# A change to a kernel

A Trainium2 kernel in Tile for eight cores. Each change is traced through the code before it is run; then its result is given, and at the end why.

## The inputs

From the reference program:

~~~python
kernel_name = 'mk_early_fusion_d1_tok_img2048_r4_8fb439'
~~~

The reference program's inputs, by name, type and shape, before any split over the cores:

~~~text
x: bfloat16 [8, 256, 64, 2]
txt: bfloat16 [8, 77, 512]
L0_tok_log_dt: bfloat16 [256]
L0_tok_B_ri: bfloat16 [256, 64, 2]
L0_tok_inv_A_real: bfloat16 [256, 64]
L0_tok_A_imag: bfloat16 [256, 64]
L0_attn_w_qkv: bfloat16 [512, 1536]
L0_attn_w_out: bfloat16 [512, 512]
L0_attn_decay_param: bfloat16 [16]
L0_ffn_w1: bfloat16 [2048, 512]
L0_ffn_b1: bfloat16 [2048]
L0_ffn_gamma: bfloat16 [2048]
L0_ffn_beta: bfloat16 [2048]
L0_ffn_w2: bfloat16 [512, 2048]
L0_ffn_b2: bfloat16 [512]
~~~

## The kernel

This version passes the check below.

~~~python
from concourse import mybir
from concourse.masks import make_identity
ALL = ("core_a", "core_b", "hbm")
F32 = mybir.dt.float32
BF = mybir.dt.bfloat16
H16 = mybir.dt.float16
ACT = mybir.ActivationFunctionType
OP = mybir.AluOpType
AX = mybir.AxisListType
ENG = mybir.EngineType
GROUPS = [list(range(8))]
LN2 = 0.6931471805599453
TILES = ((0, 128), (128, 128), (256, 77))
def input_shard_spec():
    return {
        "x": (None, ALL, None, None),
        "txt": (ALL, None, None),
        "L0_tok_log_dt": (ALL,),
        "L0_tok_B_ri": (ALL, None, None),
        "L0_tok_inv_A_real": (ALL, None),
        "L0_tok_A_imag": (ALL, None),
        "L0_ffn_w1": (ALL, None),
        "L0_ffn_w2": (None, ALL),
    }
def bc(ap, axis, n):
    v = ap.unsqueeze(axis)
    shape = list(v.shape)
    shape[axis] = n
    return v.broadcast_to(shape)
def kernel(tc, ins, outs):
    nc = tc.nc
    with tc.manual_schedule(engines={ENG.PE, ENG.Activation, ENG.DVE, ENG.SP}):
        body(tc, nc, ins, outs[0])
def body(tc, nc, ins, out):
    V, S, P, T = nc.vector, nc.scalar, nc.gpsimd, nc.tensor
    sb_cm = tc.sbuf_pool(name="sb", bufs=1)
    sb = sb_cm.__enter__()
    ps_cm = tc.psum_pool(name="ps", bufs=2)
    ps = ps_cm.__enter__()
    def bank(tag, shape, dt=F32, name="b"):
        return ps.tile(shape, dt, name=name, tag=tag, bufs=1 if tag in "oj" else 2)
    fp_cm = tc.sbuf_pool(name="fp", bufs=1)
    fp = fp_cm.__enter__()
    s1_cm = tc.sbuf_pool(name="s1", bufs=1)
    s1 = s1_cm.__enter__()
    pA = s1.tile([16, 2, 64], BF, name="pA")
    pL = s1.tile([16, 2], BF, name="pL")
    pI = s1.tile([16, 2, 64], BF, name="pI")
    pB = s1.tile([16, 2, 64, 2], BF, name="pB")
    xin = s1.tile([128, 2, 64, 2], BF, name="xin")
    S.dma_start(out=pL[:], in_=ins["L0_tok_log_dt"].rearrange("(h g) -> h g", g=2))
    nc.sync.dma_start(out=pA[:], in_=ins["L0_tok_inv_A_real"].rearrange("(h g) n -> h g n", g=2))
    S.dma_start(out=pI[:], in_=ins["L0_tok_A_imag"].rearrange("(h g) n -> h g n", g=2))
    nc.sync.dma_start(out=pB[:], in_=ins["L0_tok_B_ri"].rearrange("(h g) n r -> h g n r", g=2))
    nc.sync.dma_start(out=xin[:], in_=ins["x"].rearrange("c (h g) n r -> (c h) g n r", g=2))
    w1n = s1.tile([128, 2, 512], BF, name="w1n")
    w2n = s1.tile([128, 4, 256], BF, name="w2n")
    nc.sync.dma_start(out=w1n[:], in_=ins["L0_ffn_w1"].rearrange("(a p) d -> p a d", p=128))
    nc.sync.dma_start(out=w2n[:], in_=ins["L0_ffn_w2"].rearrange("(a p) f -> p a f", p=128))
    txn = s1.tile([77, 512], BF, name="txn")
    nc.sync.dma_start(out=txn[:], in_=ins["txt"].rearrange("b t d -> (b t) d"))
    decr = s1.tile([1, 16], BF, name="decr")
    nc.sync.dma_start(out=decr[:], in_=ins["L0_attn_decay_param"][:].unsqueeze(0))
    wq = sb.tile([128, 4, 1536], BF, name="wq")
    def load_wq(i):
        return nc.sync.dma_start(out=wq[:, i, :], in_=ins["L0_attn_w_qkv"][128 * i:128 * (i + 1), :])
    load_wq(0)
    load_wq(1)
    b1r = sb.tile([128, 2048], BF, name="b1r")
    b2b = sb.tile([128, 512], BF, name="b2b")
    gam = sb.tile([128, 2048], BF, name="gam")
    bet = sb.tile([128, 2048], BF, name="bet")
    wo = sb.tile([128, 4, 512], BF, name="wo")
    S.preload_act_table_set("natural_log_exp_and_others")
    idb = sb.tile([128, 128], BF, name="idb")
    make_identity(nc, idb[:])
    nln2 = s1.tile([128, 1], F32, name="nln2")
    P.memset(nln2[:], -LN2)
    Z = s1.tile([128, 2, 8, 2, 16], F32, name="Z")
    P.memset(Z[:, 0, 0], 1.0)
    P.memset(Z[:, 1, 0], 0.0)
    onesF = s1.tile([128, 128], F32, name="onesF")
    P.memset(onesF[:], 1.0)
    epst = sb.tile([128, 1], F32, name="epst")
    P.memset(epst[:], 1e-5)
    r1536 = sb.tile([128, 1], F32, name="r1536")
    P.memset(r1536[:], 1536.0)
    mhalf = sb.tile([128, 1], F32, name="mhalf")
    P.memset(mhalf[:], -0.5)
    idh = sb.tile([128, 128], H16, name="idh")
    P.tensor_copy(idh[:], idb[:])
    onesD = sb.tile([128, 128], BF, name="onesD")
    P.memset(onesD[:], 1.0 / 512.0)
    ones1 = sb.tile([1, 128], BF, name="ones1")
    P.memset(ones1[:], 1.0)
    sel = sb.tile([128, 28], BF, name="sel")
    P.memset(sel[:], 0.0)
    for q in range(4):
        P.memset(sel[32 * q:32 * q + 32, 12 + q:13 + q], 1.0)
    V.memset(b1r[:], 0.0)
    W = s1.tile([128, 2, 2, 8, 8, 16], BF, name="W")
    V.memset(W[0:64, :, 1].rearrange("p r c i h -> p r (c i h)"), 0.0)
    V.memset(W[64:128, :, 0].rearrange("p r c i h -> p r (c i h)"), 0.0)
    def warm(k):
        jb = bank("j", [128, 512], name="jb")
        for _ in range(k):
            T.matmul(jb[:], idb[:], wq[:, 0, 0:512], start=True, stop=True)
    pLb = s1.tile([16, 2, 64], BF, name="pLb")
    V.tensor_copy(pLb[:], bc(pL[:], 2, 64))
    fA, fL, fI = (t_[:].rearrange("h g n -> h (g n)") for t_ in (pA, pLb, pI))
    fB = pB[:].rearrange("h g n r -> h (g n) r")
    i16 = idb[0:16, 0:16]
    pp1 = bank("a", [128, 2, 16], name="pp1")
    T.matmul(pp1[:, 0], fL, i16, start=True, stop=True)
    T.matmul(pp1[:, 1], fA, i16, start=True, stop=False)
    T.matmul(pp1[:, 1], fL, i16, start=False, stop=True)
    ed = s1.tile([128, 2, 16], F32, name="ed")
    S.activation(ed[:, 1], pp1[:, 1], ACT.Exp, bias=nln2[:])
    S.activation(ed[:, 0], pp1[:, 0], ACT.Exp)
    pp2 = bank("t", [128, 3, 16], BF, name="pp2")
    T.transpose(pp2[:, 0], fI, i16)
    T.transpose(pp2[:, 1], fB[:, :, 0], i16)
    T.transpose(pp2[:, 2], fB[:, :, 1], i16)
    xp = bank("a", [128, 2, 128], BF, name="xp")
    xv = xin[:].rearrange("p g n r -> p (g n) r")
    for r in range(2):
        T.transpose(xp[:, r, :], xv[:, :, r], idb[:])
    ab = s1.tile([128, 2, 16], F32, name="ab")
    S.copy(ab[:], pp2[:, 1:3])
    C = s1.tile([128, 2, 8, 16], F32, name="C")
    S.copy(C[:].rearrange("p r c h -> p (r c h)"), xp[:].rearrange("p r f -> p (r f)"))
    dt = ed[:, 0]
    uz = s1.tile([128, 2, 16], F32, name="uz")
    V.tensor_scalar(uz[:, 0], ed[:, 1], 1.0, None, op0=OP.add, op1=OP.bypass)
    V.scalar_tensor_tensor(uz[:, 1], pp2[:, 0], 0.5, dt, op0=OP.mult, op1=OP.mult)
    sq = s1.tile([128, 2, 16], F32, name="sq")
    V.tensor_tensor(sq[:], uz[:], uz[:], op=OP.mult)
    den = s1.tile([128, 16], F32, name="den")
    V.tensor_tensor(den[:], sq[:, 0], sq[:, 1], op=OP.add)
    V.reciprocal(den[:], den[:])
    t2 = s1.tile([128, 2, 16], F32, name="t2")
    V.scalar_tensor_tensor(t2[:], uz[:], 2.0, bc(den[:], 1, 2), op0=OP.mult, op1=OP.mult)
    V.tensor_scalar(Z[:, 0, 1, 0], t2[:, 0], -1.0, None, op0=OP.add, op1=OP.bypass)
    V.tensor_scalar(Z[:, 1, 1, 0], t2[:, 1], -1.0, None, op0=OP.mult, op1=OP.bypass)
    nsq = [0]
    def csq(o, a):
        nsq[0] += 1
        p0 = s1.tile([128, 2, 16], F32, name=f"sq{nsq[0]}")
        V.tensor_tensor(p0[:], a, a, op=OP.mult)
        V.scalar_tensor_tensor(o[:, 1], a[:, 0], 2.0, a[:, 1], op0=OP.mult, op1=OP.mult)
        V.tensor_tensor(o[:, 0], p0[:, 0], p0[:, 1], op=OP.subtract)
    def cmul(eng, o, a, b, n, m, tag, cj=False):
        p0 = s1.tile([128, 2, n, m], F32, name=f"p0{tag}")
        p1 = s1.tile([128, 2, n, m], F32, name=f"p1{tag}")
        eng.tensor_tensor(p0[:], a, bc(bc(b[:, 0], 1, n), 1, 2), op=OP.mult)
        eng.tensor_tensor(p1[:], a, bc(bc(b[:, 1], 1, n), 1, 2), op=OP.mult)
        o0, o1 = (OP.add, OP.subtract) if cj else (OP.subtract, OP.add)
        eng.tensor_tensor(o[:, 0], p0[:, 0], p1[:, 1], op=o0)
        return eng.tensor_tensor(o[:, 1], p0[:, 1], p1[:, 0], op=o1)
    td = s1.tile([128, 2, 16], F32, name="td")
    P.tensor_tensor(td[:], t2[:], bc(dt, 1, 2), op=OP.mult)
    G = s1.tile([128, 2, 1, 16], F32, name="G")
    cmul(P, G[:], td[:].unsqueeze(2), ab[:], 1, 16, "g")
    Cp = s1.tile([128, 2, 8, 16], BF, name="Cp")
    cp_i = cmul(P, Cp[:], C[:], G[:, :, 0, :], 8, 16, "c")
    asum = s1.tile([128, 2], F32, name="asum")
    junk = s1.tile([128, 1024], BF, name="junk")
    S.activation(junk[:], w1n[:].rearrange("p a d -> p (a d)"), ACT.Abs, accum_out=asum[:, 0:1])
    S.activation(junk[:], w2n[:].rearrange("p a d -> p (a d)"), ACT.Abs, accum_out=asum[:, 1:2])
    psum2 = bank("t", [128, 2], name="psum2")
    T.matmul(psum2[:], onesF[:], asum[:], start=True, stop=True)
    csum = s1.tile([128, 2], F32, name="csum")
    csum_i = S.copy(csum[:], psum2[:])
    tT = sb.tile([128, 4, 77], BF, name="tT")
    ptx = bank("t", [128, 4, 78], BF, name="ptx")
    for i in range(4):
        T.transpose(ptx[:, i, 0:77], txn[:, 128 * i:128 * i + 128], idb[0:77, 0:77])
    S.copy(tT[:], ptx[:, :, 0:77])
    sqt2 = fp.tile([128, 4, 77], BF, name="sqt2")
    S.activation(sqt2[:], tT[:], ACT.Square)
    selT = sb.tile([16, 4, 128], BF, name="selT")
    pselT = bank("t", [16, 4, 128], BF, name="pselT")
    for m in range(4):
        T.transpose(pselT[:, m, :], sel[:, 12 - 4 * m:28 - 4 * m], idb[:])
    S.copy(selT[:], pselT[:])
    pdec = bank("t", [128, 16], name="pdec")
    T.matmul(pdec[:], ones1[:], decr[:], start=True, stop=True)
    dec = sb.tile([128, 4], F32, name="dec")
    for q in range(4):
        S.activation(dec[32 * q:32 * q + 32, :], pdec[32 * q:32 * q + 32, q::4], ACT.Exp, scale=-1.0)
    call = s1.tile([128, 8, 2], F32, name="call")
    with tc.issue_after(cp_i.ins):
        with tc.collective(replica_groups=GROUPS, shared_outs=[call[:]], sems=1, stream="s") as cc:
            (recv,) = cc.sems
            inc = cc.remote_dma_broadcast_einops(call[:], csum[:], remote_sem=recv, repeat="R p f -> S p R f")
            cc.wait_inc(recv, inc, acquire=[call[:]])
            call_send = cc.last_trigger
    for k in (1, 2):
        csq(Z[:, :, 2 * k, 0], Z[:, :, k, 0])
    csq(Z[:, :, 1, 1], Z[:, :, 4, 0])
    for k in (1, 2):
        csq(Z[:, :, 2 * k, 1], Z[:, :, k, 1])
    PP = s1.tile([128, 2, 8, 16], F32, name="PP")
    csq(PP[:, :, 1], Z[:, :, 4, 1])
    Zm = Z[:].rearrange("p r b c h -> p r b (c h)")
    cmul(V, Zm[:, :, 3:4], Zm[:, :, 2:3], Zm[:, :, 1], 1, 32, "z3")
    V.tensor_scalar(dec[:], dec[:], 1.0, None, op0=OP.add, op1=OP.bypass)
    Z16 = s1.tile([128, 2, 8, 2, 16], H16, name="Z16")
    Z16m = Z16[:].rearrange("p r b c h -> p r b (c h)")
    S.copy(Z16[:, :, 0:5].rearrange("p r b c h -> p r (b c h)"), Z[:, :, 0:5].rearrange("p r b c h -> p r (b c h)"))
    cmul(V, Z16m[:, :, 5:8], Zm[:, :, 1:4], Zm[:, :, 4], 3, 32, "z5")
    V.reciprocal(dec[:], dec[:])
    P16 = s1.tile([128, 2, 8, 16], H16, name="P16")
    with tc.issue_after(call_send.ins):
        pa_i = cmul(P, PP[:, :, 2:3], PP[:, :, 1:2], PP[:, :, 1], 1, 16, "pa")
    ld = load_wq(2)
    tc.add_manual_dep(ld.ins, pa_i.ins.name,
                      mybir.DependencyInfo(mybir.DependencyClass.Sync, mybir.DependencyReason.DATA),
                      reason="the small gather goes first")
    load_wq(3)
    nc.sync.dma_start(out=wo[:], in_=ins["L0_attn_w_out"].rearrange("(a p) d -> p a d", p=128))
    nc.sync.dma_start(out=b1r[0:2, :], in_=ins["L0_ffn_b1"][:].unsqueeze(0).broadcast_to([2, 2048]))
    nc.sync.dma_start(out=b2b[:], in_=ins["L0_ffn_b2"][:].unsqueeze(0).broadcast_to([128, 512]))
    nc.sync.dma_start(out=gam[:], in_=ins["L0_ffn_gamma"][:].unsqueeze(0).broadcast_to([128, 2048]))
    nc.sync.dma_start(out=bet[:], in_=ins["L0_ffn_beta"][:].unsqueeze(0).broadcast_to([128, 2048]))
    cmul(P, PP[:, :, 3:5], PP[:, :, 1:3], PP[:, :, 2], 2, 16, "pb")
    cmul(P, P16[:, :, 5:8], PP[:, :, 1:4], PP[:, :, 4], 3, 16, "pc")
    for g in range(2):
        gs = slice(64 * g, 64 * g + 64)
        for r in range(2):
            S.copy(W[gs, r, g, :, 0, :], Cp[gs, r])
    S.copy(P16[:, :, 1:5, :], PP[:, :, 1:5, :])
    mraw = s1.tile([128, 2], F32, name="mraw")
    for j in range(2):
        S.activation(junk[:, 0:8], call[:, :, j], ACT.Identity, scale=1.0 / (2048 * 512), accum_out=mraw[:, j:j + 1])
    V16 = s1.tile([128, 2, 8, 8, 16], H16, name="V16")
    vp = s1.tile([128, 4, 8, 8, 16], H16, name="vp")
    for j, (ra, rb) in enumerate(((0, 0), (1, 1), (0, 1), (1, 0))):
        V.tensor_tensor(vp[:, j], bc(Z16[:, ra, :, 1], 2, 8), bc(Z16[:, rb, :, 0], 1, 8), op=OP.mult)
    fl = "p a b h -> p (a b h)"
    V.tensor_tensor(V16[:, 0].rearrange(fl), vp[:, 0].rearrange(fl), vp[:, 1].rearrange(fl), op=OP.subtract)
    V.tensor_tensor(V16[:, 1].rearrange(fl), vp[:, 2].rearrange(fl), vp[:, 3].rearrange(fl), op=OP.add)
    thr = sb.tile([128, 2, 2], F32, name="thr")
    V.tensor_scalar(thr[:, 0], mraw[:], 1e-5, 0.5, op0=OP.max, op1=OP.mult)
    V.tensor_scalar(thr[:, 1], mraw[:], 1e-5, -0.5, op0=OP.max, op1=OP.mult)
    mw = sb.tile([128, 2], F32, name="mw")
    Vw = V16[:].rearrange("p r a b h -> p r (a b) h")
    asrc = sb.tile([128, 8, 4, 16, 2], BF, name="asrc")
    def wgroup(eng, h0, h1):
        hs, nh = slice(h0, h1), h1 - h0
        pr = s1.tile([128, 4, 8, 7, nh], BF, name=f"pr{h0}")
        for j, (ra, rb) in enumerate(((0, 0), (1, 1), (1, 0), (0, 1))):
            eng.tensor_tensor(pr[:, j], bc(Cp[:, ra, :, hs], 2, 7), bc(P16[:, rb, 1:8, hs], 1, 8), op=OP.mult)
        for g in range(2):
            gs = slice(64 * g, 64 * g + 64)
            eng.tensor_tensor(W[gs, 0, g, :, 1:8, hs], pr[gs, 0], pr[gs, 1], op=OP.add)
            eng.tensor_tensor(W[gs, 1, g, :, 1:8, hs], pr[gs, 2], pr[gs, 3], op=OP.subtract)
    kp = {b: bank("o" if b == 3 else "f", [128, 8 if b == 0 else 4, 2, 8, 4], name=f"kp{b}") for b in (0, 2, 3)}
    def wmm(h0, h1):
        for h in range(h0, h1):
            for par in range(2):
                for r in range(2):
                    b = 0 if h < 8 else h // 4
                    T.matmul(kp[b][64 * par:64 * par + 64, h - 4 * b].rearrange("p g c i -> p (g c) i"),
                             Vw[:, r, :, h], W[:, r, :, :, par::2, h].rearrange("p g c i -> p (g c) i"),
                             start=(r == 0), stop=(r == 1))
    def evac(b):
        src = kp[b][:].rearrange("p h g c i -> p h g (c i)")
        return asrc[:, :, :, 4 * b:4 * b + (4 if b else 8), :].rearrange("p c i h g -> p h g (c i)"), src
    wgroup(P, 12, 16)
    wgroup(V, 0, 8)
    wgroup(V, 8, 12)
    st2 = bank("a", [128, 2, 128], name="st2")
    for i in range(4):
        T.matmul(st2[:, 0, 0:77], onesD[:], tT[:, i, :], start=(i == 0), stop=(i == 3))
    for i in range(4):
        T.matmul(st2[:, 1, 0:77], onesD[:], sqt2[:, i, :], start=(i == 0), stop=(i == 3))
    sgs = [[s1.tile([128, 1024], BF, name=f"sg{j}{u}") for u in range(2)] for j in range(2)]
    wts = [sb.tile([128, 2, 512], BF, name=f"wt{j}") for j in range(2)]
    def sign(j, u):
        wn = (w1n, w2n)[j]
        S.activation(sgs[j][u][:], wn[:].rearrange("p a d -> p (a d)"), ACT.Sign, bias=thr[:, u, j:j + 1])
    def wtrans(j, hb_):
        wp = bank("f" if j else "t", [128, 512], name="wp")
        for c_ in range(4):
            if j == 0:
                kd, a = 2 * hb_ + c_ // 2, c_ % 2
                off = 512 * a + 128 * kd
            else:
                off = 256 * c_ + 128 * hb_
            for u in range(2):
                T.matmul(wp[:, 128 * c_:128 * c_ + 128], sgs[j][u][:, off:off + 128], idb[:],
                         start=(u == 0), stop=(u == 1))
        return wp
    lnst = {}
    def stats_act(t, st):
        n = TILES[t][1]
        mb = fp.tile([128, n], BF, name="mb", tag="mb", bufs=2)
        S.copy(mb[:], st[:, 0, 0:n])
        ms = fp.tile([128, n], F32, name="ms", tag="ms", bufs=2)
        S.activation(ms[:], st[:, 0, 0:n], ACT.Square)
        lnst[t] = (mb, ms, st)
    def hview(t):
        return tT[:] if t == 2 else kTv[:, :, 4 * t:4 * t + 4, :]
    def like(t, ap):
        return ap if t == 2 else ap.rearrange("p i (r h) -> p i r h", r=4)
    def ln_xm(t):
        n = TILES[t][1]
        mb = lnst[t][0]
        xm = fp.tile([128, 4, n], BF, name="xm", tag="xm", bufs=2)
        mv = mb[:] if t == 2 else mb[:].rearrange("p (r h) -> p r h", r=4)
        V.tensor_tensor(like(t, xm[:]), hview(t), bc(mv, 1, 4), op=OP.subtract)
        return xm
    def ln_var(t):
        n = TILES[t][1]
        _, ms, st = lnst[t]
        va = fp.tile([128, n], F32, name="va", tag="va", bufs=2)
        V.tensor_tensor(va[:], st[:, 1, 0:n], ms[:], op=OP.subtract)
        V.tensor_scalar(va[:], va[:], 0.0, None, op0=OP.max, op1=OP.bypass)
        S.activation(va[:], va[:], ACT.Ln, bias=epst[:])
        rs = fp.tile([128, n], BF, name="rs", tag="rs", bufs=2)
        S.activation(rs[:], va[:], ACT.Exp, scale=-0.5)
        return rs
    def ln_xn(t, xm, rs):
        n = TILES[t][1]
        xn = fp.tile([128, 4, n], BF, name="xn", tag="xn", bufs=3)
        V.tensor_tensor(xn[:], xm[:], bc(rs[:], 1, 4), op=OP.mult)
        return xn
    stats_act(2, st2)
    D0 = {}
    for n in (128, 77):
        D0[n] = sb.tile([128, 4, 2, n], F32, name=f"D0{n}")
        S.copy(D0[n][:].rearrange("p m s n -> p m (s n)"), bc(dec[:], 2, 2 * n))
        P.memset(D0[n][:, :, :, 0], 0.0)
    for j in range(2):
        for u in range(2):
            sign(j, u)
    warm(24)
    wmm(0, 8)
    wmm(8, 12)
    wmm(12, 16)
    xm2 = ln_xm(2)
    rs2_ = ln_var(2)
    xn2 = ln_xn(2, xm2, rs2_)
    S.copy(*evac(0))
    S.copy(*evac(2))
    V.tensor_copy(*evac(3))
    kT = sb.tile([128, 8, 128], BF, name="kT")
    with tc.collective(replica_groups=GROUPS, shared_outs=[kT[:]], sems=1, stream="k") as cc:
        (recv,) = cc.sems
        inc = cc.remote_dma_broadcast_einops(kT[:], asrc[:].rearrange("p c i h g -> p c (i h g)"),
                                             remote_sem=recv, rearrange="R P S F -> S P R F")
        cc.wait_inc(recv, inc, acquire=[kT[:]])
        kT_send = cc.last_trigger
    kTv = kT[:].rearrange("p r (i h) -> p i r h", i=4)
    wall = []
    def wsend(j):
        al = sb.tile([128, 8, 1024], BF, name=f"wall{j}")
        with tc.issue_after(kT_send.ins):
            with tc.collective(replica_groups=GROUPS, shared_outs=[al[:]], sems=1, stream=f"w{j}") as cc:
                (recv,) = cc.sems
                inc = cc.remote_dma_broadcast_einops(al[:], wts[j][:].rearrange("p a b -> p (a b)"), remote_sem=recv,
                                                     repeat="R p f -> S p R f")
                cc.wait_inc(recv, inc, acquire=[al[:]])
        wall.append(al)
    class St:
        pass
    tl = [St() for _ in TILES]
    for t, s in enumerate(tl):
        s.t, (s.t0, s.n) = t, TILES[t]
    tl[2].xn = xn2
    def proj(s, j, nm, tag="a"):
        b_ = bank(tag, [128, 4, s.n], name=nm)
        for m in range(4):
            for i in range(4):
                T.matmul(b_[:, m, :], wq[:, i, 512 * j + 128 * m:512 * j + 128 * m + 128], s.xn[:, i, :],
                         start=(i == 0), stop=(i == 3))
        return b_
    def phi_act(s, b_, nm):
        r = fp.tile([128, 4, s.n], BF, name=f"r{nm}", tag=f"r{nm}", bufs=2)
        S.activation(r[:], b_[:], ACT.Relu)
        e = fp.tile([128, 4, s.n], BF, name=f"e{nm}", tag=f"e{nm}", bufs=2)
        S.activation(e[:], b_[:], ACT.Exp)
        return e, r
    def k_sqt(s):
        sqt = fp.tile([128, 4, s.n], BF, name="sqt", tag="sqt", bufs=2)
        V.tensor_tensor(like(s.t, sqt[:]), hview(s.t), hview(s.t), op=OP.mult)
        s.sqt = sqt
    def k_stats(s):
        st = bank("t", [128, 2, 128], name="st")
        hv = hview(s.t)
        for i in range(4):
            T.matmul(st[:, 0, 0:s.n], onesD[:], hv[:, i], start=(i == 0), stop=(i == 3))
        for i in range(4):
            T.matmul(st[:, 1, 0:s.n], onesD[:], s.sqt[:, i, :], start=(i == 0), stop=(i == 3))
        stats_act(s.t, st)
    def k_norm(s):
        s.xm = ln_xm(s.t)
        s.rs = ln_var(s.t)
    def k_xn(s):
        s.xn = ln_xn(s.t, s.xm, s.rs)
    def k_k(s):
        s.ke = phi_act(s, proj(s, 1, "kps"), "k")
    def k_v(s):
        s.vps = proj(s, 2, "vps")
    def k_q(s):
        e, r = phi_act(s, proj(s, 0, "qps", "o" if s.t == 2 else "f"), "q")
        s.qx = fp.tile([128, 4, s.n], BF, name="qx", tag="qx", bufs=3)
        s.qe = e, r
    def k_phq(s):
        e, r = s.qe
        V.tensor_scalar(e[:], e[:], 1.0, None, op0=OP.min, op1=OP.bypass)
        P.tensor_tensor(s.qx[:], e[:], r[:], op=OP.add)
    def k_kv(s):
        s.kk = fp.tile([128, 4, 2, s.n], F32, name="kk", tag="kk", bufs=2)
        e, r = s.ke
        V.scalar_tensor_tensor(s.kk[:, :, 0, :], e[:], 1.0, r[:], op0=OP.min, op1=OP.add)
    def k_kv2(s):
        V.tensor_tensor(s.kk[:, :, 1, :], s.kk[:, :, 0, :], s.vps[:], op=OP.mult)
    prev = [None]
    def k_scan(s):
        n = s.n
        if prev[0] is not None:
            cr = fp.tile([128, 4, 2], F32, name="cr", tag="cr", bufs=2)
            V.tensor_tensor(cr[:], prev[0], bc(dec[:], 2, 2), op=OP.mult)
            V.tensor_tensor(s.kk[:, :, :, 0], s.kk[:, :, :, 0], cr[:], op=OP.add)
        s.ss = fp.tile([128, 4, 2, n], BF, name="ss", tag="ss", bufs=2)
        ms_ = "p m s n -> p (m s n)"
        V.tensor_tensor_scan(s.ss[:].rearrange(ms_), D0[n][:].rearrange(ms_), s.kk[:].rearrange(ms_), 0.0,
                             op0=OP.mult, op1=OP.add)
        prev[0] = s.ss[:, :, :, n - 1]
        s.num = fp.tile([128, 4, n], BF, name="num", tag="num", bufs=2)
        P.tensor_tensor(s.num[:], s.qx[:], s.ss[:, :, 1, :], op=OP.mult)
    def k_den(s):
        t1 = fp.tile([128, 4, s.n], BF, name="t1", tag="t1", bufs=2)
        V.tensor_tensor(t1[:], s.qx[:], s.ss[:, :, 0, :], op=OP.mult)
        s.pden = bank("t", [16, s.n], name="pden")
        for m in range(4):
            T.matmul(s.pden[:], sel[:, 12 - 4 * m:28 - 4 * m], t1[:, m, :], start=(m == 0), stop=(m == 3))
    def k_rden(s):
        dn = fp.tile([16, s.n], F32, name="dn", tag="dn", bufs=2)
        V.tensor_scalar(dn[:], s.pden[:], 1e-6, None, op0=OP.max, op1=OP.bypass)
        S.activation(dn[:], dn[:], ACT.Ln)
        rden = fp.tile([16, s.n], BF, name="rden", tag="rden", bufs=2)
        S.activation(rden[:], dn[:], ACT.Exp, scale=-1.0)
        s.prd = bank("t", [128, 4, s.n], name="prd")
        for m in range(4):
            T.matmul(s.prd[:, m, :], selT[:, m, :], rden[:], start=True, stop=True)
    def k_at(s):
        s.at = fp.tile([128, 4, s.n], BF, name="at", tag="at", bufs=2)
        V.tensor_tensor(s.at[:], s.num[:], s.prd[:], op=OP.mult)
    def small(n, nm, dt_=F32, w=1):
        return fp.tile([n, w], dt_, name=nm, tag=nm, bufs=3)
    def k_ph(s):
        s.ph = bank("a", [s.n, 512], name="ph")
        for i in range(4):
            T.matmul(s.ph[:, 128 * i:128 * i + 128],
                     tT[:, i, :] if s.t == 2 else hK[:, i, 4 * s.t:4 * s.t + 4, :].rearrange("p r h -> p (r h)"),
                     idb[:], start=(i == 0), stop=False, skip_group_check=True)
        for m in range(4):
            T.matmul(s.ph[:], s.at[:, m, :], wo[:, m, :], start=False, stop=(m == 3), skip_group_check=True)
    def k_bn(s):
        n = s.n
        st = small(n, "st", w=6)
        V.bn_stats(st[:], s.ph[:])
        s.mv = small(n, "mv", w=2)
        V.bn_aggr(s.mv[:], st[:])
        s.rsl = small(n, "rsl")
        P.tensor_scalar(s.rsl[:], s.mv[:, 1:2], 1e-5, 1.0, op0=OP.add, op1=OP.mult)
        P.tensor_tensor(s.rsl[:], s.rsl[:], mhalf[0:n, :], op=OP.pow)
        nm_ = small(n, "nm")
        V.tensor_scalar(nm_[:], s.mv[:, 0:1], -1.0, None, op0=OP.mult, op1=OP.bypass)
        s.cn = f2.tile([n, 512], F32, name="cn", tag="cn", bufs=2)
        S.activation(s.cn[:], s.ph[:], ACT.Identity, bias=nm_[:])
        s.hb = f2.tile([n, 512], F32, name="hb", tag="hb", bufs=3)
        P.tensor_scalar(s.hb[:], s.cn[:], s.mv[:, 0:1], 1.0, op0=OP.add, op1=OP.mult)
        P.tensor_tensor(s.hb[:], s.hb[:], b2b[0:n, :], op=OP.add)
    def k_am(s):
        n = s.n
        am = small(n, "am")
        V.tensor_reduce(am[:], s.cn[:], axis=AX.X, op=OP.max, apply_absolute_value=True)
        m2 = small(n, "m2a")
        V.tensor_scalar(m2[:], am[:], s.rsl[:], 1e-5, op0=OP.mult, op1=OP.max)
        rc = small(n, "rca")
        V.reciprocal(rc[:], m2[:])
        qs = small(n, "qsa")
        V.tensor_scalar(qs[:], rc[:], s.rsl[:], 127.0, op0=OP.mult, op1=OP.mult)
        s.q1 = f2.tile([n, 512], H16, name="q1", tag="q1", bufs=2)
        S.activation(s.q1[:], s.cn[:], ACT.Identity, bias=r1536[0:n, :], scale=qs[:])
        iv = small(n, "iv")
        V.tensor_scalar(iv[:], rc[:], imw[0:n, 0:1], 254.0, op0=OP.mult, op1=OP.mult)
        s.dq1 = small(n, "dqa")
        V.tensor_scalar(s.dq1[:], m2[:], mw[0:n, 0:1], 0.5 / 127.0, op0=OP.mult, op1=OP.mult)
        s.hl = hls[s.t]
        V.tensor_copy(s.hl[:, 0:1], iv[:])
        V.tensor_tensor(s.hl[:, 1:2], iv[:], s.hl[:, 0:1], op=OP.subtract)
    def k_xq(s):
        n = s.n
        pt = bank("t", [128, 4, 128], H16, name="pt")
        for i in range(4):
            T.transpose(pt[:, i, 0:n], s.q1[:, 128 * i:128 * i + 128], idh[0:n, 0:n])
        pb = bank("t", [128, 128], BF, name="pb")
        T.transpose(pb[:, 0:n], s.hl[:], idb[0:n, 0:n])
        s.xq = f2.tile([128, 4, n], BF, name="xq", tag="xq", bufs=2)
        V.tensor_scalar(s.xq[:], pt[:, :, 0:n], -1536.0, None, op0=OP.add, op1=OP.bypass)
        s.hlT = f2.tile([128, n], BF, name="hlT", tag="hlT", bufs=2)
        V.tensor_copy(s.hlT[:], pb[:, 0:n])
        s.g = f2.tile([n, 2048], H16, name="g", tag="g", bufs=2)
        s.sa = small(n, "sa", w=4)
        s.s2 = small(n, "s2", w=4)
    def k_f1(s, f):
        pf = bank("f", [s.n, 512], name="pf")
        for i in range(4):
            T.matmul(pf[:].rearrange("p (r f) -> p r f", r=2), s.xq[:, i, :], w1all[:, 2 * f:2 * f + 2, i, :],
                     start=(i == 0), stop=False)
        T.matmul(pf[:], s.hlT[:], b1r[:, 512 * f:512 * f + 512], start=False, stop=True)
        S.activation(s.g[:, 512 * f:512 * f + 512], pf[:], ACT.Gelu, scale=s.dq1[:], accum_out=s.sa[:, f:f + 1])
    def k_sq(s, f):
        jk = f2.tile([s.n, 512], H16, name="jk", tag="jk", bufs=2)
        S.activation(jk[:], s.g[:, 512 * f:512 * f + 512], ACT.Square, accum_out=s.s2[:, f:f + 1])
    def k_ms(s):
        n = s.n
        s.mu = small(n, "mu")
        mm = small(n, "mm")
        vr = small(n, "vr")
        s4 = small(n, "s4")
        V.tensor_reduce(s.mu[:], s.sa[:], axis=AX.X, op=OP.add)
        V.tensor_reduce(s4[:], s.s2[:], axis=AX.X, op=OP.add)
        V.tensor_scalar(s.mu[:], s.mu[:], 1.0 / 2048.0, None, op0=OP.mult, op1=OP.bypass)
        V.tensor_tensor(mm[:], s.mu[:], s.mu[:], op=OP.mult)
        V.scalar_tensor_tensor(vr[:], s4[:], 1.0 / 2048.0, mm[:], op0=OP.mult, op1=OP.subtract)
        s.rs2 = small(n, "rs2")
        P.tensor_scalar(s.rs2[:], vr[:], 0.0, 1e-5, op0=OP.max, op1=OP.add)
        P.tensor_tensor(s.rs2[:], s.rs2[:], mhalf[0:n, :], op=OP.pow)
    PC = 1664
    def k_y(s):
        n = s.n
        y = s.y = f2.tile([n, 2048], H16, name="y", tag="y", bufs=2)
        V.tensor_scalar(y[:, PC:], s.g[:, PC:], s.mu[:], s.rs2[:], op0=OP.subtract, op1=OP.mult)
        P.tensor_tensor(y[:, PC:], y[:, PC:], gam[0:n, PC:], op=OP.mult)
        P.tensor_tensor(y[:, PC:], y[:, PC:], bet[0:n, PC:], op=OP.add)
        V.tensor_scalar(y[:, 0:PC], s.g[:, 0:PC], s.mu[:], s.rs2[:], op0=OP.subtract, op1=OP.mult)
        V.tensor_tensor(y[:, 0:PC], y[:, 0:PC], gam[0:n, 0:PC], op=OP.mult)
        V.tensor_tensor(y[:, 0:PC], y[:, 0:PC], bet[0:n, 0:PC], op=OP.add)
    def k_am2(s):
        n = s.n
        am = small(n, "am2")
        V.tensor_reduce(am[:], s.y[:], axis=AX.X, op=OP.max, apply_absolute_value=True)
        m2 = small(n, "m2b")
        V.tensor_scalar(m2[:], am[:], 1e-5, None, op0=OP.max, op1=OP.bypass)
        rc = small(n, "rcb")
        V.reciprocal(rc[:], m2[:])
        s.qs2 = small(n, "qsb")
        V.tensor_scalar(s.qs2[:], rc[:], 127.0, None, op0=OP.mult, op1=OP.bypass)
        s.dq2 = small(n, "dqb")
        V.tensor_scalar(s.dq2[:], m2[:], mw[0:n, 1:2], 0.5 / 127.0, op0=OP.mult, op1=OP.mult)
        s.q2 = f2.tile([n, 2048], H16, name="q2", tag="q2", bufs=2)
        s.gq = f2.tile([128, 16, n], BF, name="gq", tag="gq", bufs=2)
    def k_q2(s, hf):
        c0 = 1024 * hf
        if s.t == 2:
            V.tensor_scalar(s.q2[:, c0:c0 + 1024], s.y[:, c0:c0 + 1024], s.qs2[:], 1536.0, op0=OP.mult, op1=OP.add)
        else:
            S.activation(s.q2[:, c0:c0 + 1024], s.y[:, c0:c0 + 1024], ACT.Identity, bias=r1536[0:s.n, :],
                         scale=s.qs2[:])
    def k_pg(s, hf):
        n = s.n
        pg = bank("t", [128, 8, 128], H16, name="pg")
        for i in range(8):
            c0 = 128 * (8 * hf + i)
            T.transpose(pg[:, i, 0:n], s.q2[:, c0:c0 + 128], idh[0:n, 0:n])
        V.tensor_scalar(s.gq[:, 8 * hf:8 * hf + 8, :], pg[:, :, 0:n], -1536.0, None, op0=OP.add, op1=OP.bypass)
    def k_po(s, hf):
        if hf == 0:
            s.po = bank("o", [s.n, 512], name="po")
        for i in range(8 * hf, 8 * hf + 8):
            T.matmul(s.po[:], s.gq[:, i, :], w2all[:, i, :], start=(i == 0), stop=(i == 15))
    def k_out(s):
        t, t0, n = s.t, s.t0, s.n
        ot = f2.tile([n, 512], BF, name="ot", tag="ot", bufs=2)
        V.scalar_tensor_tensor(ot[:], s.po[:], s.dq2[:], s.hb[:], op0=OP.mult, op1=OP.add)
        og = f2.tile([n, 8, 512], BF, name="og", tag="og", bufs=2)
        with tc.collective(replica_groups=GROUPS, shared_outs=[og[:]], sems=1, stream=f"o{t}") as cc:
            (recv,) = cc.sems
            inc = cc.remote_dma_broadcast_einops(og[:], ot[:], remote_sem=recv, repeat="R p f -> S p R f")
            cc.wait_inc(recv, inc, acquire=[og[:]])
        nc.sync.dma_start(out=out[:, t0:t0 + n, :].rearrange("b p d -> p b d"), in_=og[:])
    A, B, X = tl
    k_k(X)
    k_q(X)
    k_sqt(A)
    k_sqt(B)
    k_stats(A)
    k_v(X)
    k_stats(B)
    k_kv(X)
    k_phq(X)
    k_norm(A)
    k_xn(A)
    k_norm(B)
    k_kv2(X)
    k_xn(B)
    hK = sb.tile([128, 4, 8, 32], BF, name="hK")
    for t_ in range(2):
        P.tensor_copy(hK[:, :, 4 * t_:4 * t_ + 4, :], kTv[:, :, 4 * t_:4 * t_ + 4, :])
    V.tensor_scalar(mw[:], mraw[:], 1e-5, None, op0=OP.max, op1=OP.bypass)
    imw = sb.tile([128, 2], F32, name="imw")
    V.reciprocal(imw[:], mw[:])
    s1_cm.__exit__(None, None, None)
    f2_cm = tc.sbuf_pool(name="f2", bufs=1, reuse_waits="tile")
    f2 = f2_cm.__enter__()
    hls = []
    for n in (128, 128, 77):
        h_ = fp.tile([n, 128], BF, name=f"hl{len(hls)}")
        P.memset(h_[:], 0.0)
        hls.append(h_)
    k_k(A)
    k_q(A)
    k_v(A)
    k_kv(A)
    k_phq(A)
    k_kv2(A)
    k_scan(A)
    k_k(B)
    k_q(B)
    k_v(B)
    wps = [[wtrans(j, 0), wtrans(j, 1)] for j in range(2)]
    for j in range(2):
        for h_ in range(2):
            S.copy(wts[j][:, h_], wps[j][h_][:])
    wsend(0)
    wsend(1)
    w1all = wall[0][:].rearrange("p r (k f) -> p r k f", k=4)
    w2all = wall[1][:].rearrange("p r (b d) -> p (r b) d", b=2)
    k_den(A)
    k_kv(B)
    k_phq(B)
    k_kv2(B)
    k_rden(A)
    warm(3)
    k_scan(B)
    k_at(A)
    k_ph(A)
    k_den(B)
    k_scan(X)
    warm(2)
    k_bn(A)
    k_rden(B)
    k_den(X)
    k_am(A)
    warm(2)
    k_at(B)
    k_ph(B)
    k_rden(X)
    k_bn(B)
    k_xq(A)
    k_at(X)
    dummy = fp.tile([1, 1], F32, name="dummy")
    S.activation(dummy[:], X.at[0:1, 0, 0:1], ACT.Gelu)
    k_f1(A, 0)
    k_ph(X)
    k_am(B)
    k_bn(X)
    k_f1(A, 1)
    k_sq(A, 0)
    k_xq(B)
    k_f1(A, 2)
    k_am(X)
    k_sq(A, 1)
    k_f1(A, 3)
    k_sq(A, 2)
    k_f1(B, 0)
    k_sq(A, 3)
    k_xq(X)
    k_f1(B, 1)
    k_ms(A)
    k_y(A)
    k_sq(B, 0)
    k_f1(B, 2)
    k_sq(B, 1)
    k_f1(B, 3)
    k_sq(B, 2)
    k_sq(B, 3)
    k_f1(X, 0)
    k_am2(A)
    k_ms(B)
    k_q2(A, 0)
    k_f1(X, 1)
    k_sq(X, 0)
    k_q2(A, 1)
    k_sq(X, 1)
    k_y(B)
    k_pg(A, 0)
    k_f1(X, 2)
    k_pg(A, 1)
    k_sq(X, 2)
    k_f1(X, 3)
    k_sq(X, 3)
    k_po(A, 0)
    k_po(A, 1)
    k_am2(B)
    k_q2(B, 0)
    k_q2(B, 1)
    k_ms(X)
    k_y(X)
    k_out(A)
    warm(3)
    k_pg(B, 0)
    k_pg(B, 1)
    k_po(B, 0)
    k_po(B, 1)
    k_am2(X)
    k_out(B)
    warm(8)
    k_q2(X, 0)
    k_pg(X, 0)
    k_q2(X, 1)
    warm(2)
    k_pg(X, 1)
    k_po(X, 0)
    k_po(X, 1)
    k_out(X)
    f2_cm.__exit__(None, None, None)
    fp_cm.__exit__(None, None, None)
    ps_cm.__exit__(None, None, None)
    sb_cm.__exit__(None, None, None)
~~~

## The check

Each version is built for the chip and then run in the instruction-level simulator with its race detector on. The run must end, and the outputs must be finite and agree with the reference within bounds. A version can fail by a data race, a semaphore race, a deadlock, NaN or inf, wrong values, a read of memory that it has not written, or a refusal by the build. The simulator fills memory that was never written with NaN and refuses most reads of bytes that still belong to an earlier tile. Tile gives a tile its slot at its first write; tiles of one tag take their slots in the order in which the code first writes them, while other ready work may be reordered; a deadlock over slots is found when the kernel is built.

## Change 1, to the kernel above

~~~diff
--- before.py
+++ after.py
@@ -233,18 +233,20 @@
     mraw = s1.tile([128, 2], F32, name="mraw")
     for j in range(2):
         S.activation(junk[:, 0:8], call[:, :, j], ACT.Identity, scale=1.0 / (2048 * 512), accum_out=mraw[:, j:j + 1])
-    V16 = s1.tile([128, 2, 8, 8, 16], H16, name="V16")
+    V16 = s1.tile([128, 2, 2, 64, 16], H16, name="V16")
     vp = s1.tile([128, 4, 8, 8, 16], H16, name="vp")
     for j, (ra, rb) in enumerate(((0, 0), (1, 1), (0, 1), (1, 0))):
         V.tensor_tensor(vp[:, j], bc(Z16[:, ra, :, 1], 2, 8), bc(Z16[:, rb, :, 0], 1, 8), op=OP.mult)
     fl = "p a b h -> p (a b h)"
-    V.tensor_tensor(V16[:, 0].rearrange(fl), vp[:, 0].rearrange(fl), vp[:, 1].rearrange(fl), op=OP.subtract)
-    V.tensor_tensor(V16[:, 1].rearrange(fl), vp[:, 2].rearrange(fl), vp[:, 3].rearrange(fl), op=OP.add)
+    for r, o_ in ((0, OP.subtract), (1, OP.add)):
+        V.tensor_tensor(V16[:, r, 0].rearrange("p j h -> p (j h)"), vp[:, 2 * r].rearrange(fl),
+                        vp[:, 2 * r + 1].rearrange(fl), op=o_)
+        S.copy(V16[:, r, 1].rearrange("p j h -> p (j h)"), V16[:, r, 0].rearrange("p j h -> p (j h)"))
     thr = sb.tile([128, 2, 2], F32, name="thr")
     V.tensor_scalar(thr[:, 0], mraw[:], 1e-5, 0.5, op0=OP.max, op1=OP.mult)
     V.tensor_scalar(thr[:, 1], mraw[:], 1e-5, -0.5, op0=OP.max, op1=OP.mult)
     mw = sb.tile([128, 2], F32, name="mw")
-    Vw = V16[:].rearrange("p r a b h -> p r (a b) h")
+    Vw = V16[:].rearrange("p r d j h -> p r (d j) h")
     asrc = sb.tile([128, 8, 4, 16, 2], BF, name="asrc")
     def wgroup(eng, h0, h1):
         hs, nh = slice(h0, h1), h1 - h0
@@ -255,18 +257,17 @@
             gs = slice(64 * g, 64 * g + 64)
             eng.tensor_tensor(W[gs, 0, g, :, 1:8, hs], pr[gs, 0], pr[gs, 1], op=OP.add)
             eng.tensor_tensor(W[gs, 1, g, :, 1:8, hs], pr[gs, 2], pr[gs, 3], op=OP.subtract)
-    kp = {b: bank("o" if b == 3 else "f", [128, 8 if b == 0 else 4, 2, 8, 4], name=f"kp{b}") for b in (0, 2, 3)}
-    def wmm(h0, h1):
-        for h in range(h0, h1):
-            for par in range(2):
-                for r in range(2):
-                    b = 0 if h < 8 else h // 4
-                    T.matmul(kp[b][64 * par:64 * par + 64, h - 4 * b].rearrange("p g c i -> p (g c) i"),
-                             Vw[:, r, :, h], W[:, r, :, :, par::2, h].rearrange("p g c i -> p (g c) i"),
-                             start=(r == 0), stop=(r == 1))
-    def evac(b):
-        src = kp[b][:].rearrange("p h g c i -> p h g (c i)")
-        return asrc[:, :, :, 4 * b:4 * b + (4 if b else 8), :].rearrange("p c i h g -> p h g (c i)"), src
+    kp = [bank("ffot"[b], [128, 4, 2, 8, 8], name=f"kp{b}") for b in range(4)]
+    def wmm(b):
+        for h in range(4):
+            for r in range(2):
+                T.matmul(kp[b][:, h].rearrange("p g c i -> p (g c i)"), Vw[:, r, :, 4 * b + h],
+                         W[:, r, :, :, :, 4 * b + h].rearrange("p g c i -> p (g c i)"),
+                         start=(r == 0), stop=(r == 1))
+    def evac(b, par):
+        gs = slice(64 * par, 64 * par + 64)
+        src = kp[b][gs, :, :, :, par::2].rearrange("p h g c i -> p (h g) c i")
+        return asrc[gs, :, :, 4 * b:4 * b + 4, :].rearrange("p c i h g -> p (h g) c i"), src
     wgroup(P, 12, 16)
     wgroup(V, 0, 8)
     wgroup(V, 8, 12)
@@ -332,19 +333,22 @@
         D0[n] = sb.tile([128, 4, 2, n], F32, name=f"D0{n}")
         S.copy(D0[n][:].rearrange("p m s n -> p m (s n)"), bc(dec[:], 2, 2 * n))
         P.memset(D0[n][:, :, :, 0], 0.0)
-    for j in range(2):
-        for u in range(2):
-            sign(j, u)
-    warm(24)
-    wmm(0, 8)
-    wmm(8, 12)
-    wmm(12, 16)
+    warm(28)
+    wmm(0)
+    wmm(1)
+    wmm(3)
+    wmm(2)
+    for b in range(2):
+        for par in range(2):
+            S.copy(*evac(b, par))
     xm2 = ln_xm(2)
     rs2_ = ln_var(2)
+    V.tensor_copy(*evac(3, 0))
+    S.copy(*evac(3, 1))
+    V.tensor_copy(*evac(2, 0))
+    S.copy(*evac(2, 1))
     xn2 = ln_xn(2, xm2, rs2_)
-    S.copy(*evac(0))
-    S.copy(*evac(2))
-    V.tensor_copy(*evac(3))
+    warm(3)
     kT = sb.tile([128, 8, 128], BF, name="kT")
     with tc.collective(replica_groups=GROUPS, shared_outs=[kT[:]], sems=1, stream="k") as cc:
         (recv,) = cc.sems
@@ -443,7 +447,8 @@
         S.activation(dn[:], dn[:], ACT.Ln)
         rden = fp.tile([16, s.n], BF, name="rden", tag="rden", bufs=2)
         S.activation(rden[:], dn[:], ACT.Exp, scale=-1.0)
-        s.prd = bank("t", [128, 4, s.n], name="prd")
+        s.rden = rden
+        s.prd = bank("o" if s.t == 2 else "t", [128, 4, s.n], name="prd")
         for m in range(4):
             T.matmul(s.prd[:, m, :], selT[:, m, :], rden[:], start=True, stop=True)
     def k_at(s):
@@ -451,12 +456,13 @@
         V.tensor_tensor(s.at[:], s.num[:], s.prd[:], op=OP.mult)
     def small(n, nm, dt_=F32, w=1):
         return fp.tile([n, w], dt_, name=nm, tag=nm, bufs=3)
-    def k_ph(s):
+    def k_ph0(s):
         s.ph = bank("a", [s.n, 512], name="ph")
         for i in range(4):
             T.matmul(s.ph[:, 128 * i:128 * i + 128],
                      tT[:, i, :] if s.t == 2 else hK[:, i, 4 * s.t:4 * s.t + 4, :].rearrange("p r h -> p (r h)"),
                      idb[:], start=(i == 0), stop=False, skip_group_check=True)
+    def k_ph(s):
         for m in range(4):
             T.matmul(s.ph[:], s.at[:, m, :], wo[:, m, :], start=False, stop=(m == 3), skip_group_check=True)
     def k_bn(s):
@@ -532,9 +538,8 @@
         s.rs2 = small(n, "rs2")
         P.tensor_scalar(s.rs2[:], vr[:], 0.0, 1e-5, op0=OP.max, op1=OP.add)
         P.tensor_tensor(s.rs2[:], s.rs2[:], mhalf[0:n, :], op=OP.pow)
-    PC = 1664
     def k_y(s):
-        n = s.n
+        n, PC = s.n, (1408, 1408, 1664)[s.t]
         y = s.y = f2.tile([n, 2048], H16, name="y", tag="y", bufs=2)
         V.tensor_scalar(y[:, PC:], s.g[:, PC:], s.mu[:], s.rs2[:], op0=OP.subtract, op1=OP.mult)
         P.tensor_tensor(y[:, PC:], y[:, PC:], gam[0:n, PC:], op=OP.mult)
@@ -579,23 +584,26 @@
         t, t0, n = s.t, s.t0, s.n
         ot = f2.tile([n, 512], BF, name="ot", tag="ot", bufs=2)
         V.scalar_tensor_tensor(ot[:], s.po[:], s.dq2[:], s.hb[:], op0=OP.mult, op1=OP.add)
-        og = f2.tile([n, 8, 512], BF, name="og", tag="og", bufs=2)
+        og = f2.tile([n, 8, 512], BF, name="og", tag="og", bufs=3)
         with tc.collective(replica_groups=GROUPS, shared_outs=[og[:]], sems=1, stream=f"o{t}") as cc:
             (recv,) = cc.sems
             inc = cc.remote_dma_broadcast_einops(og[:], ot[:], remote_sem=recv, repeat="R p f -> S p R f")
             cc.wait_inc(recv, inc, acquire=[og[:]])
         nc.sync.dma_start(out=out[:, t0:t0 + n, :].rearrange("b p d -> p b d"), in_=og[:])
     A, B, X = tl
+    for j in range(2):
+        for u in range(2):
+            sign(j, u)
     k_k(X)
     k_q(X)
     k_sqt(A)
     k_sqt(B)
     k_stats(A)
     k_v(X)
-    k_stats(B)
     k_kv(X)
     k_phq(X)
     k_norm(A)
+    k_stats(B)
     k_xn(A)
     k_norm(B)
     k_kv2(X)
@@ -636,29 +644,34 @@
     k_kv(B)
     k_phq(B)
     k_kv2(B)
+    warm(2)
     k_rden(A)
+    warm(3)
+    k_ph0(A)
     warm(3)
     k_scan(B)
     k_at(A)
     k_ph(A)
     k_den(B)
     k_scan(X)
-    warm(2)
+    warm(3)
     k_bn(A)
     k_rden(B)
+    k_ph0(B)
     k_den(X)
+    warm(2)
     k_am(A)
-    warm(2)
+    k_rden(X)
+    dummy = fp.tile([1, 1], F32, name="dummy")
+    S.activation(dummy[:], X.rden[0:1, 0:1], ACT.Gelu)
+    k_xq(A)
     k_at(B)
     k_ph(B)
-    k_rden(X)
-    k_bn(B)
-    k_xq(A)
     k_at(X)
-    dummy = fp.tile([1, 1], F32, name="dummy")
-    S.activation(dummy[:], X.at[0:1, 0, 0:1], ACT.Gelu)
+    k_ph0(X)
     k_f1(A, 0)
     k_ph(X)
+    k_bn(B)
     k_am(B)
     k_bn(X)
     k_f1(A, 1)
@@ -682,36 +695,36 @@
     k_sq(B, 2)
     k_sq(B, 3)
     k_f1(X, 0)
+    k_ms(B)
     k_am2(A)
-    k_ms(B)
-    k_q2(A, 0)
     k_f1(X, 1)
     k_sq(X, 0)
+    k_q2(A, 0)
+    k_f1(X, 2)
     k_q2(A, 1)
     k_sq(X, 1)
+    k_f1(X, 3)
+    k_sq(X, 2)
+    k_sq(X, 3)
     k_y(B)
+    warm(2)
     k_pg(A, 0)
-    k_f1(X, 2)
     k_pg(A, 1)
-    k_sq(X, 2)
-    k_f1(X, 3)
-    k_sq(X, 3)
+    k_ms(X)
     k_po(A, 0)
     k_po(A, 1)
     k_am2(B)
     k_q2(B, 0)
     k_q2(B, 1)
-    k_ms(X)
     k_y(X)
     k_out(A)
-    warm(3)
+    warm(6)
     k_pg(B, 0)
     k_pg(B, 1)
     k_po(B, 0)
     k_po(B, 1)
     k_am2(X)
-    k_out(B)
-    warm(8)
+    warm(6)
     k_q2(X, 0)
     k_pg(X, 0)
     k_q2(X, 1)
@@ -719,6 +732,7 @@
     k_pg(X, 1)
     k_po(X, 0)
     k_po(X, 1)
+    k_out(B)
     k_out(X)
     f2_cm.__exit__(None, None, None)
     fp_cm.__exit__(None, None, None)
~~~

### Trace

**Step 1, hunks in order.**
- V16: s1 tile doubles to `[128, 2, 2, 64, 16]` fp16; two `S.copy` fill half d=1. `Vw` merges (d j).
- kp/wmm/evac: four PSUM tiles, tags f, f, o, t; 128-row outputs; `evac(b, par)`.
- Signs move behind the kT send; warm 28; wmm order 0, 1, 3, 2; evacuations split between ACT and DVE.
- `s.rden` kept; prd of X moves to tag o.
- `k_ph` splits into `k_ph0` and `k_ph`.
- `PC` becomes 1408, 1408, 1664.
- og: bufs 3. `k_stats(B)` comes after `k_norm(A)`.
- Middle schedule: k_ph0(A), k_ph0(B), k_rden(X), dummy and k_xq(A) before k_at(B); k_bn(B) later.
- Tail: k_ms, k_q2, k_f1 reordered; `k_out(B)` after `k_po(X, 1)`.

**Step 2, V16 writers.** For r=0, DVE writes `V16[:, 0, 0]`, 64·16 = 1024 elements, from vp[0] minus vp[1]; ACT then copies it to `V16[:, 0, 1]`. For r=1 the sources are vp[2] and vp[3] with add, as before. Are all bytes that `Vw` reads written? d=0 by DVE and d=1 by ACT, for both r. Merging (d j) has strides 1024 and 16, and 64·16 = 1024, so the operand is one run of 128 columns. ACT reaches these copies after the mraw activations, which wait for the small gather; that gather depends on csum and Pool, not on V16.

**Step 3, the matmuls.** A kp tile is 4·2·8·8·4 = 2048 bytes, one bank. For b=0, h=0, the output is 128 rows by columns 0–127, and W gives p, g·c·i = 2·8·8 = 128 with strides 1024, 128, 16, which merge. The last trip in order is b=2, h=3: head 11, columns 384–511. Does `start` of h=1 harm h=0? It clears the bank's bits and not its data (the Trainium skill's PSUM page), and h=0's two-matmul group is finished. Row 64·par+j now holds all eight i; the old code put only i = par::2 there.

**Step 4, evac.** Source `kp[b][gs, :, :, :, par::2]`: h step 128 and g step 64 merge to 8; c 8; i 4 at step 2. Destination asrc: h step 2 and g step 1 merge to 8; c step 128; i step 32. Both are `(h g) c i`, 8·8·4 on 64 partitions from 0 or 64. Heads 4b..4b+3 for b=0..3 cover 16, and both par cover 128 rows, so asrc is fully written before the broadcast. DVE reading kp3 rows 0–63 beside ACT on rows 64–127 touches different quadrants, which the skill's PSUM page measures as clean.

**Step 5, tag o, one slot.** Order: kp2, qps X, prd X, po A, po B, po X. qps X waits for both evac(2) reads, placed earlier on DVE and ACT. prd X follows the Relu and Exp of qps X; po A follows k_at(X).

Then po X is first written while po B's reader, `V.scalar_tensor_tensor(ot[:], s.po[:]...)` of `k_out(B)`, stands later in the code. Is that a cycle? PE stops at the first matmul of `k_po(X, 0)`. DVE must reach k_out(B): before it come k_q2(X) and the two `k_pg(X, *)` evacuations, whose transposes precede k_po(X) on PE. So DVE gets there; its inputs po B, dq2, hb exist; ot is in its second slot. po B is released and PE goes on. k_out(X) comes after it on DVE. The cost is a stall.

**Step 6, tag t, two slots.** kp3 follows pselT and pdec, long read. st A and st B follow; st B can take kp3's slot, whose evacuations precede. Then wp, wp, pden A, prd A, pden B, prd B, pden X, pt A, pb A.

At `k_xq(A)`, prd B is still held, because k_at(B) now comes later. pden X is freed by dn of k_rden(X), so pt takes that slot. pb finds both full. DVE's next instruction is the xq `tensor_scalar`, which needs only pt; it frees pt, pb is transposed, hlT is copied, then k_at(B) runs. No cycle closes. pt B and pb B come later, after these are free.

**Step 7, tags a and f.** ph A takes kps B's slot (Relu and Exp earlier), ph B takes vps B's (k_kv2(B) earlier on DVE). ph X takes ph A's, read by `bn_stats` and cn in k_bn(A), before k_ph0(X). ph B remains until k_bn(B), and no fourth tile comes. f: kp0 and kp1 are evacuated by ACT before qps A; the later pf tiles are freed by each Gelu.

**Step 8, ph split.** `start=(i == 0)` clears ph's bank once; i=1..3 overwrite cleared bits; the wo matmuls add. The interposed warm, pden and prd use other banks. hK was written by Pool before.

**Step 9, dummy and tables.** rden X is written by ACT's Exp just before dummy, with bufs 2. After it ACT has Identity, Gelu, Square and no Ln or Exp, since all three k_rden precede.

**Step 10, rotating SBUF tiles.** cn X needs cn A, last read in k_am(A) and k_bn(A)'s hb. at X needs at A, used in k_ph(A). g X needs k_y(A), ahead on DVE. mb and ms of B reuse slots of tile 2, used by ln_xm(2) and ln_var(2). q2(A, 0) needs k_am2(A), which needs only k_y(A). k_ms(X) follows sq(X, 3). Both PC halves cover 0–2048.

**Step 11, space.** sb is about 82,240 bytes, fp about 45,090. f2: cn 4096, hb 6144, q1 2048, xq 2048, hlT 512, g 8192, jk 2048, y 8192, q2 8192, gq 8192, ot 2048, og 24,576, in all 76,288; s1 is about 63,400. The peak is about 203,620 against about 212,800 usable, a margin of about 9 KB.

**Step 12, signs and streams.** The signs read thr, w1n and w2n, and the sgs are written before `wtrans`. No collective is added; o0, o1, o2 keep their order.

**Step 13, forecast.** No fault was found. The riskiest new access is po X in the only o slot ahead of k_out(B) in the code; it closes because the `scalar_tensor_tensor` of k_out(B) depends on nothing PE does after `k_po(X, 0)`. What remains is how the builder treats that late release. A pass is expected.

Verdict before the run: it passes the check (chance of passing: 86 in 100).

### Result

The version passed the check.

## Why change 1 passed

A near version deadlocked:

~~~text
concourse.bass_interp.DeadlockException: Deadlock detected!
Tile og_1418 (needed by I-1420, InstRemoteDMABroadcastHostgenTriggerAnt from kernel.py::588) is waiting for a slot of tag 'og' (without tag= or offset=, a tile's tag is its name) of pool 'f2' (bufs=2); all of that tag's slots are held by og_1295, og_1409.
Tile pt_941 (needed by I-942, InstMatmult from kernel.py::507) is waiting for a slot of tag 't' of pool 'ps' (bufs=2); all of that tag's slots are held by prd_893, prd_934.
If the tiles on a line above must be live at the same time, raise bufs= for their tag or give some of them another tag.
[cut]
~~~

From that version to this one:

~~~diff
--- before.py
+++ after.py
@@ -449,5 +449,5 @@
         S.activation(rden[:], dn[:], ACT.Exp, scale=-1.0)
         s.rden = rden
-        s.prd = bank("t", [128, 4, s.n], name="prd")
+        s.prd = bank("o" if s.t == 2 else "t", [128, 4, s.n], name="prd")
         for m in range(4):
             T.matmul(s.prd[:, m, :], selT[:, m, :], rden[:], start=True, stop=True)
@@ -585,5 +585,5 @@
         ot = f2.tile([n, 512], BF, name="ot", tag="ot", bufs=2)
         V.scalar_tensor_tensor(ot[:], s.po[:], s.dq2[:], s.hb[:], op0=OP.mult, op1=OP.add)
-        og = f2.tile([n, 8, 512], BF, name="og", tag="og", bufs=2)
+        og = f2.tile([n, 8, 512], BF, name="og", tag="og", bufs=3)
         with tc.collective(replica_groups=GROUPS, shared_outs=[og[:]], sems=1, stream=f"o{t}") as cc:
             (recv,) = cc.sems
~~~

The easiest place to break is `k_xq(A)`, which in this version stands before `k_at(B)` and `k_at(X)`. Tag `t` has two slots. At that point prd of B is unread, because its reader is the `s.prd` multiply of `k_at(B)`, later in DVE's order.

If prd of X also sits in `t`, both slots are taken. The first transpose into `pt` then cannot start, DVE waits at the `s.xq` evacuation that reads `pt`, and `k_at(B)` lies behind it. The near version's message says this: `pt_941` waits while `prd_893` and `prd_934` hold tag `t`; prd of A is read in `k_at(A)`, before `k_xq(A)` on DVE, so by code order these are prd of B and of X.

`s.prd = bank("o" if s.t == 2 else "t", ...)` keeps prd of X out of `t`. The `dn` read frees pden of X, `pt` takes that slot, the xq read frees it for `pb`, and DVE reaches `k_at(B)`.

The rule comes from the message and the code: a slot is freed only after its tile's last access, for prd the read in `k_at`, and DVE is in `manual_schedule`, so that reader cannot pass an earlier DVE instruction.

The message also names `og_1418`, with two slots held. `bufs=3` gives each of three tiles its own slot. Whether two alone would deadlock is not run; that line is likely a consequence of the stall.

On a chip. No chip run of this version is shown, and a pass in the simulator leaves that open.

The trace in hindsight. The forecast was right. Step 6 decided it: with prd X in `o` (step 5), "pden X is freed by dn of k_rden(X), so pt takes that slot" is exactly what the near version lacks, and its `pb` hand-over is right too.

The byte counts hold on recount: f2 sums to 76,288 with og at 3 · 8192 = 24,576, and each kp tile is 2048 bytes.

There are two gaps. Step 6 never says that `t` with prd X would deadlock, and step 13 ranks po X above it. og was only counted in steps 1 and 11; its slot wait was never traced, though three slots for three tiles close it. The pass settles step 13's doubt about po X's late release at build.

To carry over. When work that needs a fresh PSUM slot is moved ahead of the reader of an older tile of the same tag, list the tiles live at that point, and check that, unless another slot of the tag comes free first, neither that reader nor any instruction before it on a manually ordered engine waits for the new tile or for anything a manually ordered PE does after the new tile's first write.
